# A change to a kernel

A Trainium2 kernel in Tile for eight cores. Each change is traced through the code before it is run; then its result is given, and at the end why.

## The inputs

From the reference program:

~~~python
kernel_name = 'mk_seq_preln_d1_jaxref_r4_45ac32'
~~~

The reference program's inputs, by name, type and shape, before any split over the cores:

~~~text
L0_attn_x: bfloat16 [2, 2048, 256]
L0_attn_W_B: bfloat16 [16, 256]
L0_attn_W_C: bfloat16 [16, 256]
L0_attn_W_dt1: bfloat16 [64, 256]
L0_attn_W_dt2: bfloat16 [256, 64]
L0_attn_b_dt2: bfloat16 [256]
L0_attn_log_A: bfloat16 [256, 16]
L0_attn_D_skip: bfloat16 [256]
L0_ffn_Wr: bfloat16 [256, 8]
L0_ffn_br: bfloat16 [8]
L0_ffn_W1: bfloat16 [8, 256, 1024]
L0_ffn_b1: bfloat16 [8, 1024]
L0_ffn_W2: bfloat16 [8, 1024, 256]
L0_ffn_b2: bfloat16 [8, 256]
~~~

## The kernel

This version passes the check below.

~~~python
from contextlib import ExitStack
import concourse.bass as bass
import concourse.tile as tile
from concourse import mybir
from concourse.kernels.custom_comms.mesh import tile_mesh_allgather_device
A = mybir.ActivationFunctionType
OP = mybir.AluOpType
AX = mybir.AxisListType
F32 = mybir.dt.float32
F16 = mybir.dt.float16
BF = mybir.dt.bfloat16
PSUM = bass.MemoryType.PSUM
GROUP = [list(range(8))]
A2A = "R P S F -> S P R F"
T, D, N, R, E, H = 2048, 256, 16, 64, 8, 1024
NB = 4
TB = T // NB
KB = TB // 128
CAP = 128
QUARTER = ("core_b", "hbm")
def input_shard_spec():
    return {
        "L0_attn_x": ("core_a", None, None),
        "L0_attn_W_dt2": (QUARTER, None),
        "L0_attn_b_dt2": (QUARTER,),
        "L0_attn_log_A": (QUARTER, None),
        "L0_attn_D_skip": (QUARTER,),
    }
def bc(ap, axis, n):
    v = ap.unsqueeze(axis)
    return v.broadcast_to([n if i == axis else d for i, d in enumerate(v.shape)])
def kernel(tc, ins, outs):
    nc = tc.nc
    out = outs[0]
    x = ins["L0_attn_x"]
    V, S, G, PE = nc.vector, nc.scalar, nc.gpsimd, nc.tensor
    with (
        tc.tile_pool(name="const", bufs=1) as cp,
        tc.tile_pool(name="wts", bufs=1) as wp,
        tc.tile_pool(name="keep", bufs=1) as kp,
    ):
        xt = [kp.tile([128, KB, D], BF, name=f"xt{j}") for j in range(NB)]
        xo = [kp.tile([128, KB, 64], BF, name=f"xo{j}") for j in range(NB)]
        wst = cp.tile([96, D], BF, name="wst")
        wd2 = cp.tile([64, R], BF, name="wd2")
        la = cp.tile([128, N], BF, name="la")
        lat = cp.tile([8, 128], BF, name="lat")
        wd2T = cp.tile([65, 128], BF, name="wd2T")
        dsk = cp.tile([64, 1], BF, name="dsk")
        logA = ins["L0_attn_log_A"]
        S.preload_act_table_set("natural_log_exp_and_others")
        xsrc = x[0, :, :].rearrange("(j k p) d -> j p k d", j=NB, p=128)
        nc.sync.dma_start(out=xt[0][:, 0:2], in_=xsrc[0][:, 0:2])
        nc.sync.dma_start(out=xt[0][:, 2:4], in_=xsrc[0][:, 2:4])
        nc.scalar.dma_start(out=wst[0:16, :], in_=ins["L0_attn_W_B"][:, :])
        nc.scalar.dma_start(out=wst[16:32, :], in_=ins["L0_attn_W_C"][:, :])
        nc.scalar.dma_start(out=wst[32:96, :], in_=ins["L0_attn_W_dt1"][:, :])
        nc.scalar.dma_start(out=wd2[:], in_=ins["L0_attn_W_dt2"][:, :])
        nc.scalar.dma_start(out=la[0:64, :], in_=logA[:, :])
        nc.scalar.dma_start(out=la[64:128, :], in_=logA[:, :])
        pid = nc.sync.partition_id()
        dq = pid % 4
        def load_xo(j):
            src = x[0, j * TB:(j + 1) * TB, bass.ds(dq * 64, 64)].rearrange("(k p) d -> p k d", p=128)
            nc.sync.dma_start(out=xo[j][:], in_=src)
        load_xo(0)
        nc.sync.dma_start(out=wd2T[64:65, 0:64], in_=ins["L0_attn_b_dt2"][None, :])
        nc.sync.dma_start(out=wd2T[64:65, 64:128], in_=ins["L0_attn_b_dt2"][None, :])
        nc.sync.dma_start(out=lat[:], in_=logA[:, :].flatten().rearrange("(i p) -> i p", p=128))
        nc.sync.dma_start(out=dsk[:], in_=ins["L0_attn_D_skip"][:].unsqueeze(1))
        nc.sync.dma_start(out=xt[1][:], in_=xsrc[1])
        load_xo(1)
        ones = cp.tile([128, 128], F32, name="ones")
        idf = cp.tile([128, 128], F32, name="idf")
        G.memset(ones[:], 1.0)
        G.affine_select(out=idf[:], in_=ones[:], compare_op=OP.is_equal, fill=0.0, base=0,
                        pattern=[[-1, 128]], channel_multiplier=1)
        idb = cp.tile([128, 128], BF, name="idb")
        idh = cp.tile([128, 128], F16, name="idh")
        nidh = cp.tile([128, 128], F16, name="nidh")
        G.tensor_copy(idh[:], idf[:])
        G.tensor_copy(idb[:], idf[:])
        eps = cp.tile([128, 1], F32, name="eps")
        V.memset(eps[:], 1e-5)
        wbr = cp.tile([128, 2, 128], BF, name="wbr")
        wcr = cp.tile([128, 2, 128], BF, name="wcr")
        wd1T = cp.tile([128, 2, R], BF, name="wd1T")
        selA = cp.tile([128, 64, N], F16, name="selA")
        ysel = cp.tile([128, 8, 128], F16, name="ysel")
        ninv = cp.tile([128, 128], F16, name="ninv")
        d1 = [kp.tile([65, TB], BF, name=f"d1{j}") for j in range(2)]
        for j in range(2):
            V.memset(d1[j][64:65, :], 1.0)
        V.memset(ysel[:], 0.0)
        V.memset(ninv[:], 0.0)
        w_all = [kp.tile([128, 2 + T], F16, name=f"w_all{i}") for i in range(8)]
        for i in range(8):
            G.memset(w_all[i][:, 0:2], 0.0)
        xd = [kp.tile([128, TB], F16, name=f"xd{j}") for j in range(2)]
        x1 = kp.tile([128, NB, D], F32, name="x1")
        xn2 = kp.tile([128, NB, D], F16, name="xn2")
        oh = kp.tile([128, NB, E], F16, name="oh")
        wr = cp.tile([128, 2, E], BF, name="wr")
        wrf = cp.tile([128, 2, E], F32, name="wrf")
        brb = cp.tile([128, E], BF, name="brb")
        iota8 = cp.tile([128, E], F32, name="iota8")
        G.iota(iota8[:], pattern=[[1, E]], base=0, channel_multiplier=0, allow_small_or_imprecise_dtypes=True)
        w1 = wp.tile([128, E, 2, H], BF, name="w1")
        w2 = wp.tile([128, E, 8, D], BF, name="w2")
        b1p = wp.tile([128, H], BF, name="b1p")
        b2p = wp.tile([128, D], BF, name="b2p")
        G.memset(b1p[:], 0.0)
        G.memset(b2p[:], 0.0)
        def load_expert(e):
            nc.sync.dma_start(out=w1[:, e], in_=ins["L0_ffn_W1"][e].rearrange("(k p) h -> p k h", p=128))
            nc.sync.dma_start(out=w2[:, e], in_=ins["L0_ffn_W2"][e].rearrange("(k p) d -> p k d", p=128))
        with (
            tc.tile_pool(name="wk", bufs=2) as wk,
            tc.tile_pool(name="hot", bufs=4) as hot,
            tc.tile_pool(name="ptp", bufs=1, space=PSUM) as ptp,
            tc.tile_pool(name="pdw", bufs=2, space=PSUM) as pdw,
            ExitStack() as sched,
        ):
            sched.enter_context(tc.manual_schedule())
            def wprep1():
                p = ptp.tile([128, 2, 96], BF, name="pw", tag="tp")
                for k in range(2):
                    PE.transpose(p[:, k, :], wst[:, k * 128:(k + 1) * 128], idb[0:96, 0:96])
                S.copy(wd1T[:], p[:, :, 32:96])
                for k in range(2):
                    S.copy(wbr[:, k].rearrange("p (r n) -> p r n", n=N), bc(p[:, k, 0:16], 1, 8))
                for k in range(2):
                    S.copy(wcr[:, k].rearrange("p (r n) -> p r n", n=N), bc(p[:, k, 16:32], 1, 8))
                p = ptp.tile([64, 64], BF, name="pw2", tag="pj", bufs=2)
                PE.transpose(p[:], wd2[:], idb[0:64, 0:64])
                S.copy(wd2T[0:64, 0:128].rearrange("p (a r) -> p a r", a=2), bc(p[:], 1, 2))
            Aq = cp.tile([128, N], F32, name="Aq")
            nA = cp.tile([128, N], F32, name="nA")
            inv = cp.tile([64, N], F32, name="inv")
            Ap = cp.tile([128, 8], F32, name="Ap")
            d8 = cp.tile([128, 8], F32, name="d8")
            def wprep2():
                S.activation(Aq[:], la[:], A.Exp)
                V.tensor_scalar(nA[:], Aq[:], -1.0, None, OP.mult)
                for h in range(2):
                    o = slice(64 * h, 64 * h + 64)
                    V.tensor_tensor(selA[o], bc(idf[o, o], 2, N), bc(nA[o], 1, 64), OP.mult)
            def wprep3():
                G.tensor_scalar(nidh[:], idf[:], -1.0, None, OP.mult)
                p = ptp.tile([128, 8], BF, name="pw4", tag="py")
                PE.transpose(p[:], lat[:], idb[0:8, 0:8])
                S.activation(Ap[:], p[:], A.Exp)
                V.tensor_scalar(Ap[:], Ap[:], -1.0, 1e-8, OP.mult, OP.add)
                V.reciprocal(Ap[:], Ap[:])
                V.tensor_reduce(d8[:], idf[:].rearrange("p (a n) -> p a n", n=N), AX.X, OP.add)
                for i in range(8):
                    G.tensor_scalar(ysel[:, i, 8 * i:8 * i + 8], d8[:], Ap[:, i:i + 1], None, OP.mult)
                V.tensor_scalar(inv[:], Aq[0:64], -1.0, 1e-8, OP.mult, OP.add)
                V.reciprocal(inv[:], inv[:])
                V.tensor_scalar(inv[:], inv[:], -1.0, None, OP.mult)
                p = ptp.tile([16, 64], F32, name="pw3", tag="py")
                PE.transpose(p[:], inv[:], idf[0:64, 0:64])
                S.copy(ninv[0:16, 0:64], p[:])
            blk = [dict() for _ in range(NB)]
            def p0(j, ks):
                B = blk[j]
                if ks[0] == 0:
                    B["st"] = wk.tile([128, KB, 6], F32, name="st")
                    B["mv"] = wk.tile([128, KB, 2], F32, name="mv")
                for k in ks:
                    V.bn_stats(B["st"][:, k], xt[j][:, k])
                for k in ks:
                    V.bn_aggr(B["mv"][:, k], B["st"][:, k])
            def p1(j):
                B = blk[j]
                B["rs"] = rs = wk.tile([128, KB], F32, name="rs")
                B["nm"] = nm = wk.tile([128, KB], F32, name="nm")
                S.activation(rs[:], B["mv"][:, :, 1], A.Ln, bias=eps[:])
                S.activation(rs[:], rs[:], A.Exp, scale=-0.5)
                V.scalar_tensor_tensor(nm[:], B["mv"][:, :, 0], -1.0, rs[:], OP.mult, OP.mult)
            def p2(j):
                B = blk[j]
                B["xn"] = wk.tile([128, KB, D], F16, name="xn")
                B["xon"] = wk.tile([128, KB, 64], F16, name="xon")
                rs, nm = B["rs"], B["nm"]
                for k in range(KB):
                    S.activation(B["xon"][:, k], xo[j][:, k], A.Identity, bias=nm[:, k:k + 1], scale=rs[:, k:k + 1])
                for k in range(KB):
                    if j == 0:
                        V.tensor_scalar(B["xn"][:, k], xt[j][:, k], rs[:, k:k + 1], nm[:, k:k + 1], OP.mult, OP.add)
                    else:
                        S.activation(B["xn"][:, k], xt[j][:, k], A.Identity, bias=nm[:, k:k + 1], scale=rs[:, k:k + 1])
            def p3(j):
                B = blk[j]
                po = ptp.tile([64, TB], F16, name="po", tag="pj", bufs=2)
                for k in range(KB):
                    PE.transpose(po[:, k * 128:(k + 1) * 128], B["xon"][:, k], idh[:])
                B["xoT"] = wk.tile([64, TB], F16, name="xoT")
                S.copy(B["xoT"][:], po[:])
                B["xrep"] = wk.tile([128, 8, TB], F16, name="xrep")
                for i in range(8):
                    nc.sync.dma_start(out=B["xrep"][:, i], in_=bc(B["xoT"][8 * i:8 * i + 8, :], 1, 16))
                pt = ptp.tile([128, 2, TB], F16, name="pt", tag="tp")
                for h in range(2):
                    for k in range(KB):
                        PE.transpose(pt[:, h, k * 128:(k + 1) * 128], B["xn"][:, k, h * 128:(h + 1) * 128], idh[:])
                B["xnT"] = wk.tile([128, 2, TB], F16, name="xnT")
                for h in range(2):
                    (V.tensor_copy if j == 0 and h else S.copy)(B["xnT"][:, h], pt[:, h])
            def loads(j):
                if j + 2 < NB:
                    nc.sync.dma_start(out=xt[j + 2][:], in_=xsrc[j + 2])
                    load_xo(j + 2)
                if j == 0:
                    nc.sync.dma_start(out=wr[:], in_=ins["L0_ffn_Wr"][:, :].rearrange("(k p) e -> p k e", p=128))
                    nc.sync.dma_start(out=brb[:], in_=ins["L0_ffn_br"][:].partition_broadcast(128))
                    nc.sync.dma_start(out=b1p[0:8, :], in_=ins["L0_ffn_b1"][:, :])
                    nc.sync.dma_start(out=b2p[0:8, :], in_=ins["L0_ffn_b2"][:, :])
                    V.tensor_copy(wrf[:], wr[:])
                load_expert(2 * j)
                load_expert(2 * j + 1)
            def p4(j):
                B = blk[j]
                pd = ptp.tile([64, TB], F32, name="pd", tag="pj", bufs=2)
                for k in range(2):
                    PE.matmul(pd[:], wd1T[:, k], B["xnT"][:, k], start=k == 0, stop=k == 1)
                B["d1"] = d1[j % 2]
                S.copy(B["d1"][0:64], pd[:])
            def proj(j, wsrc, name):
                B = blk[j]
                pb = ptp.tile([128, TB], F32, name="pb", tag="pj", bufs=2)
                for k in range(2):
                    PE.matmul(pb[:], wsrc[:, k], B["xnT"][:, k], start=k == 0, stop=k == 1)
                B[name] = wk.tile([128, TB], F16, name=name)
                S.copy(B[name][:], pb[:])
            def p5(j):
                B = blk[j]
                pr = ptp.tile([128, TB], F32, name="pr", tag="tp")
                PE.matmul(pr[:], wd2T[:], B["d1"][:], start=True, stop=True)
                B["xd"] = xd[j % 2]
                ab = wk.tile([128, TB], F32, name="ab")
                S.activation(ab[64:128], pr[64:128], A.Abs)
                S.activation(B["xd"][0:64], pr[0:64], A.Relu)
                S.activation(ab[64:128], ab[64:128], A.Exp, scale=-1.0)
                S.activation(B["xd"][64:128], ab[64:128], A.Ln, bias=1.0)
            def p7(j):
                B = blk[j]
                CB = wk.tile([128, TB], F16, name="CB")
                (V if j == 0 else G).tensor_tensor(CB[:], B["Br"][:], B["Cr"][:], OP.mult)
                B["CB"] = CB
            def p8(j):
                B = blk[j]
                pc = ptp.tile([128, TB], F32, name="pc", tag="tp")
                PE.matmul(pc[:], ninv[:], B["CB"][:], start=True, stop=True)
                B["m"] = wk.tile([64, TB], F16, name="m")
                V.scalar_tensor_tensor(B["m"][:], pc[0:64], dsk[:], B["xoT"][:], OP.add, OP.mult)
            stp = [dict() for _ in range(8 * NB)]
            def st_w(s):
                j, i = divmod(s, 8)
                o = 2 + j * TB
                (V if s < 4 else G).tensor_tensor(w_all[i][:, o:o + TB], blk[j]["xrep"][:, i], blk[j]["Br"][:], OP.mult)
            def st_pa(s):
                j, i = divmod(s, 8)
                pa = pdw.tile([128, TB], F32, name="pa")
                PE.matmul(pa[:], selA[:, 8 * i:8 * i + 8, :].rearrange("p a n -> p (a n)"), blk[j]["xd"][:], start=True, stop=True)
                stp[s]["a"] = hot.tile([128, TB], F32, name="a")
                S.activation(stp[s]["a"][:], pa[:], A.Exp)
            def st_dw(s):
                j, i = divmod(s, 8)
                o = 2 + j * TB
                stp[s]["pw"] = pw = pdw.tile([128, TB], F32, name="pw")
                PE.matmul(pw[:], idh[:], w_all[i][:, o:o + TB], start=True, stop=False)
                PE.matmul(pw[:], nidh[:], w_all[i][:, o - 1:o - 1 + TB], start=False, stop=True)
            def st_scan(s):
                j, i = divmod(s, 8)
                g = wk.tile([128, TB], F16, name=f"g{i}")
                stp[s]["g"] = g
                V.tensor_tensor_scan(g[:], stp[s]["pw"][:], stp[s]["a"][:],
                                     0.0 if j == 0 else stp[s - 8]["g"][:, TB - 1:TB], OP.add, OP.mult)
            def st_q(s):
                j, i = divmod(s, 8)
                stp[s]["q"] = hot.tile([128, TB], F16, name="q")
                (G if i in (2, 5) else V).tensor_tensor(stp[s]["q"][:], stp[s]["g"][:], blk[j]["Cr"][:], OP.mult)
            def st_y(s):
                j, i = divmod(s, 8)
                if i == 0:
                    blk[j]["py"] = ptp.tile([128, TB], F32, name="py", tag="py")
                py = blk[j]["py"]
                PE.matmul(py[:], ysel[:, i], stp[s]["q"][:], start=i == 0, stop=i == 7)
                if i == 0:
                    for k in range(KB):
                        PE.matmul(py[0:64, k * 128:(k + 1) * 128], xo[j][:, k], idb[:], start=False, stop=False, skip_group_check=True)
                    PE.matmul(py[:], idh[0:64, :], blk[j]["m"][:], start=False, stop=False)
            def fin(j):
                B = blk[j]
                snd = wk.tile([64, 8, 64], F16, name="snd")
                S.copy(snd[:].rearrange("p a b -> p (a b)"), B["py"][0:64, :])
                B["snd"] = snd
            def open_a2a(j):
                B = blk[j]
                B["rcv"] = wk.tile([64, 8, 64], F16, name="rcv")
                B["ccx"] = tc.collective(replica_groups=GROUP, shared_outs=[B["rcv"][:]], sems=1)
                B["cc"] = B["ccx"].__enter__()
            def send_a2a(j):
                B = blk[j]
                inc = B["cc"].remote_dma_broadcast_einops(B["rcv"][:], B["snd"][:], remote_sem=B["cc"].sems[0],
                                                          rearrange=A2A)
                B["cc"].wait_inc(B["cc"].sems[0], inc, acquire=[B["rcv"][:]])
                B["ccx"].__exit__(None, None, None)
            def r0(j):
                B = blk[j]
                rp = wk.tile([64, 4, 2, 64], F16, name="rp")
                V.tensor_copy(rp[:], B["rcv"][:].rearrange("p (b q) t -> p q b t", q=4))
                px = ptp.tile([128, D], F16, name="px", tag="tp")
                for c in range(4):
                    PE.transpose(px[:, c * 64:(c + 1) * 64], rp[:, c].rearrange("p b t -> p (b t)"), idh[0:64, 0:64])
                S.copy(x1[:, j], px[:])
            def r1(j):
                B = blk[j]
                st2 = wk.tile([128, 6], F32, name="st2")
                B["mv2"] = mv2 = wk.tile([128, 2], F32, name="mv2")
                B["rs2"] = rs2 = wk.tile([128, 1], F32, name="rs2")
                V.bn_stats(st2[:], x1[:, j])
                V.bn_aggr(mv2[:], st2[:])
                S.activation(rs2[:], mv2[:, 1:2], A.Ln, bias=eps[:])
                S.activation(rs2[:], rs2[:], A.Exp, scale=-0.5)
            def r2(j):
                B = blk[j]
                B["xf"] = xf = wk.tile([128, D], F32, name="xf")
                V.tensor_scalar(xf[:], x1[:, j], B["mv2"][:, 0:1], B["rs2"][:], OP.subtract, OP.mult)
                S.copy(xn2[:, j], xf[:])
                pf = ptp.tile([128, 2, 128], F32, name="pf", tag="tp")
                for k in range(2):
                    PE.transpose(pf[:, k], xf[:, k * 128:(k + 1) * 128], idf[:])
                B["xfT"] = wk.tile([128, 2, 128], F32, name="xfT")
                S.copy(B["xfT"][:], pf[:])
            def r3(j):
                B = blk[j]
                pl = ptp.tile([128, E], F32, name="pl", tag="tp")
                for k in range(2):
                    PE.matmul(pl[:], B["xfT"][:, k], wrf[:, k], start=k == 0, stop=k == 1)
                lg = wk.tile([128, E], F32, name="lg")
                V.tensor_tensor(lg[:], pl[:], brb[:], OP.add)
                mx = wk.tile([128, 8], F32, name="mx")
                mi = wk.tile([128, 8], mybir.dt.uint32, name="mi")
                V.max(mx[:], lg[:])
                V.max_index(mi[:], mx[:], lg[:])
                mf = wk.tile([128, 1], F32, name="mf")
                V.tensor_copy(mf[:], mi[:, 0:1])
                V.tensor_scalar(oh[:, j], iota8[:], mf[:], None, OP.is_equal)
            def route(j):
                return [lambda: r0(j), lambda: r1(j), lambda: r2(j), lambda: r3(j)]
            todo = {}
            def at(s, f, *args):
                todo.setdefault(s, []).append(lambda: f(*args))
            for j in range(NB):
                o = 8 * j
                if j:
                    n = [0, 0, 1, 1, 2, 2, 3, 3, 4, 4, 5, 3] if j == 1 else [o + k for k in (-14, -13, -12, -11, -10, -9, -8, -7, -6, -5, -3, -8)]
                    at(n[0], p0, j, [0, 1])
                    at(n[1], p0, j, [2, 3])
                    at(n[2], p1, j)
                    at(n[3], p2, j)
                    at(n[4], p3, j)
                    at(n[5], p4, j)
                    at(n[6], proj, j, wbr, "Br")
                    at(n[7], p5, j)
                    at(n[8], proj, j, wcr, "Cr")
                    at(n[9], p7, j)
                    at(n[10], p8, j)
                    at(n[11], loads, j)
                at(o + 4, open_a2a, j)
                at(o + 10, fin, j)
                at(o + 11, send_a2a, j)
                at(o + 14, r0, j)
                at(o + 15, r1, j)
                at(o + 16, r2, j)
                at(o + 17, r3, j)
            NS = 8 * NB
            stages = ((3, st_w), (2, st_pa), (1, st_dw), (0, st_scan), (-1, st_q), (-3, st_y))
            p0(0, [0, 1])
            p0(0, [2, 3])
            p1(0)
            p2(0)
            wprep1()
            p3(0)
            p4(0)
            wprep2()
            p5(0)
            proj(0, wbr, "Br")
            st_w(0)
            st_w(1)
            st_pa(0)
            wprep3()
            st_w(2)
            st_dw(0)
            st_pa(1)
            proj(0, wcr, "Cr")
            loads(0)
            todo.setdefault(1, []).extend([lambda: p7(0)])
            todo.setdefault(2, []).extend([lambda: p8(0)])
            for s in range(0, NS + 18):
                for off, f in stages:
                    if max(0, off) <= s + off < NS:
                        f(s + off)
                for f in todo.get(s, []):
                    f()
        with (
            tc.tile_pool(name="mk", bufs=1) as mk,
            tc.tile_pool(name="mw", bufs=2) as mw,
        ):
            iot = mk.tile([128, E * CAP], F16, name="iot")
            G.iota(iot[:], pattern=[[1, E * CAP]], base=0, channel_multiplier=0, allow_small_or_imprecise_dtypes=True)
            iop = mk.tile([128, E], F32, name="iop")
            G.iota(iop[:], pattern=[[CAP, E]], base=0, channel_multiplier=1, allow_small_or_imprecise_dtypes=True)
            ebase = mk.tile([128, E], F32, name="ebase")
            G.iota(ebase[:], pattern=[[CAP, E]], base=0, channel_multiplier=0, allow_small_or_imprecise_dtypes=True)
            tri = mk.tile([128, 128], F16, name="tri")
            onh = mk.tile([128, 128], F16, name="onh")
            V.memset(onh[:], 1.0)
            G.affine_select(out=tri[:], in_=onh[:], compare_op=OP.is_gt, fill=0.0, base=0,
                            pattern=[[1, 128]], channel_multiplier=-1)
            selb = mk.tile([128, E, 128], BF, name="selb")
            V.tensor_copy(selb[:], bc(idf[:, 0:8], 2, 128))
            pos = mk.tile([128, NB, E], F32, name="pos")
            rank = mk.tile([128, NB], F32, name="rank")
            eb = mk.tile([128, NB], F32, name="eb")
            ohT = mk.tile([128, NB, 128], BF, name="ohT")
            V.memset(ohT[:], 0.0)
            with tc.tile_pool(name="pr1", bufs=1, space=PSUM) as pr1:
                pp = pr1.tile([128, NB, E], F32, name="pp")
                for j in range(NB):
                    for k in range(j + 1):
                        PE.matmul(pp[:, j], tri[:] if k == j else onh[:], oh[:, k], start=k == 0, stop=k == j)
                tmp = mk.tile([128, NB, E], F32, name="tmp")
                V.tensor_tensor(tmp[:], pp[:], oh[:], OP.mult)
                V.tensor_reduce(rank[:], tmp[:], AX.X, OP.add)
                V.tensor_tensor(tmp[:], bc(ebase[:], 1, NB), oh[:], OP.mult)
                V.tensor_reduce(eb[:], tmp[:], AX.X, OP.add)
                po2 = pr1.tile([8, NB, 128], F16, name="po2")
                for j in range(NB):
                    PE.transpose(po2[:, j], oh[:, j], idh[:])
                V.tensor_copy(ohT[0:8], po2[:])
                pcn = pr1.tile([128, E], F32, name="pcn")
                for j in range(NB):
                    PE.matmul(pcn[:], onh[:], oh[:, j], start=j == 0, stop=j == NB - 1)
                cmx = mk.tile([128, 1], F32, name="cmx")
                V.tensor_reduce(cmx[:], pcn[:], AX.X, OP.max)
                cmi = mk.tile([128, 1], mybir.dt.int32, name="cmi")
                V.tensor_copy(cmi[:], cmx[:])
            y = mk.tile([128, NB, D], F32, name="y")
            def moe_round(rd):
                dest = mw.tile([128, NB], F32, name="dest")
                ok = mw.tile([128, NB], F32, name="ok")
                rr = mw.tile([128, NB], F32, name="rr")
                V.tensor_scalar(rr[:], rank[:], float(-rd * CAP), None, OP.add)
                V.tensor_scalar(ok[:], rr[:], 0.0, None, OP.is_lt)
                V.tensor_scalar(dest[:], rr[:], float(CAP), None, OP.is_ge)
                V.tensor_tensor(ok[:], ok[:], dest[:], OP.add)
                V.tensor_tensor(dest[:], rr[:], eb[:], OP.add)
                V.scalar_tensor_tensor(dest[:], ok[:], -4096.0, dest[:], OP.mult, OP.add)
                V.tensor_scalar(dest[:], dest[:], -1.0, None, OP.max)
                with tc.tile_pool(name=f"pg{rd}", bufs=2, space=PSUM) as pg:
                    perm = mw.tile([128, NB, E * CAP], F16, name="perm", bufs=1)
                    for j in range(NB):
                        V.tensor_scalar(perm[:, j], iot[:], dest[:, j:j + 1], None, OP.is_equal)
                    db = mw.tile([128, NB, 128], F16, name="db")
                    V.tensor_copy(db[:], bc(dest[:], 2, 128))
                    pdr = pg.tile([128, NB, 128], F32, name="pdr", bufs=1)
                    for j in range(NB):
                        PE.matmul(pdr[:, j], db[:, j], idh[:], start=True, stop=True)
                    drow = mw.tile([128, NB * 128], F16, name="drow")
                    S.copy(drow[:], pdr[:].rearrange("p a b -> p (a b)"))
                    permT = mw.tile([128, E, NB * 128], F16, name="permT", bufs=1)
                    for e in range(E):
                        V.tensor_scalar(permT[:, e], drow[:], iop[:, e:e + 1], None, OP.is_equal)
                    xs = mw.tile([128, 2, E * CAP], BF, name="xs")
                    for s in range(E * CAP // 512):
                        for h in range(2):
                            pxs = pg.tile([128, 512], F32, name="pxs", bufs=1)
                            for j in range(NB):
                                PE.matmul(pxs[:], xn2[:, j, h * 128:(h + 1) * 128], perm[:, j, s * 512:(s + 1) * 512],
                                          start=j == 0, stop=j == NB - 1)
                            (S.copy if h else V.tensor_copy)(xs[:, h, s * 512:(s + 1) * 512], pxs[:])
                    ys = mw.tile([128, E, D], F16, name="ys")
                    for e in range(E):
                        ph = pg.tile([128, 8, CAP], F32, name="ph")
                        for hb in range(8):
                            for k in range(2):
                                PE.matmul(ph[:, hb], w1[:, e, k, hb * 128:(hb + 1) * 128], xs[:, k, e * CAP:(e + 1) * CAP],
                                          start=k == 0, stop=False)
                            PE.matmul(ph[:, hb], b1p[:, hb * 128:(hb + 1) * 128], selb[:, e, 0:CAP], start=False, stop=True)
                        hg = mw.tile([128, 8, CAP], BF, name="hg")
                        S.activation(hg[:], ph[:], A.Gelu)
                        pys = pg.tile([128, D], F32, name="pys", bufs=1)
                        for hb in range(8):
                            PE.matmul(pys[:], hg[:, hb], w2[:, e, hb], start=hb == 0, stop=hb == 7)
                        V.tensor_copy(ys[:, e], pys[:])
                    for j in range(NB):
                        pu = pg.tile([128, D], F32, name="pu", bufs=1)
                        for e in range(E):
                            PE.matmul(pu[:], permT[:, e, j * 128:(j + 1) * 128], ys[:, e], start=e == 0,
                                      stop=(rd > 0 and e == E - 1))
                        if rd == 0:
                            PE.matmul(pu[:], ohT[:, j], b2p[:], start=False, stop=True)
                            V.tensor_tensor(y[:, j], pu[:], x1[:, j], OP.add)
                        else:
                            V.tensor_tensor(y[:, j], pu[:], y[:, j], OP.add)
            moe_round(0)
            yb = mk.tile([128, NB, D], BF, name="yb")
            ev = mk.tile([128, 8, NB, D], BF, name="ev")
            V.tensor_copy(yb[:], y[:])
            tile_mesh_allgather_device(tc, ev[:].rearrange("p r j d -> p r (j d)"), yb[:].rearrange("p j d -> p (j d)"),
                                       "R p f -> S p R f", replica_groups=GROUP)
            for b in range(2):
                for j in range(NB):
                    dst = out[b, j * TB:(j + 1) * TB, :].rearrange("(r i) d -> i r d", r=8)
                    (nc.sync if j % 2 else nc.scalar).dma_start(out=dst, in_=ev[b * 64:(b + 1) * 64, :, j, :])
~~~

## The check

Each version is built for the chip and then run in the instruction-level simulator with its race detector on. The run must end, and the outputs must be finite and agree with the reference within bounds. A version can fail by a data race, a semaphore race, a deadlock, NaN or inf, wrong values, a read of memory that it has not written, or a refusal by the build. The simulator fills memory that was never written with NaN and refuses most reads of bytes that still belong to an earlier tile. Tile gives a tile its slot at its first write; tiles of one tag take their slots in the order in which the code first writes them, while other ready work may be reordered; a deadlock over slots is found when the kernel is built.

## Change 1, to the kernel above

~~~diff
--- before.py
+++ after.py
@@ -2,7 +2,6 @@
 import concourse.bass as bass
 import concourse.tile as tile
 from concourse import mybir
-from concourse.kernels.custom_comms.mesh import tile_mesh_allgather_device
 A = mybir.ActivationFunctionType
 OP = mybir.AluOpType
 AX = mybir.AxisListType
@@ -56,8 +55,7 @@
         nc.scalar.dma_start(out=wst[16:32, :], in_=ins["L0_attn_W_C"][:, :])
         nc.scalar.dma_start(out=wst[32:96, :], in_=ins["L0_attn_W_dt1"][:, :])
         nc.scalar.dma_start(out=wd2[:], in_=ins["L0_attn_W_dt2"][:, :])
-        nc.scalar.dma_start(out=la[0:64, :], in_=logA[:, :])
-        nc.scalar.dma_start(out=la[64:128, :], in_=logA[:, :])
+        nc.scalar.dma_start(out=xt[1][:], in_=xsrc[1])
         pid = nc.sync.partition_id()
         dq = pid % 4
         def load_xo(j):
@@ -68,7 +66,6 @@
         nc.sync.dma_start(out=wd2T[64:65, 64:128], in_=ins["L0_attn_b_dt2"][None, :])
         nc.sync.dma_start(out=lat[:], in_=logA[:, :].flatten().rearrange("(i p) -> i p", p=128))
         nc.sync.dma_start(out=dsk[:], in_=ins["L0_attn_D_skip"][:].unsqueeze(1))
-        nc.sync.dma_start(out=xt[1][:], in_=xsrc[1])
         load_xo(1)
         ones = cp.tile([128, 128], F32, name="ones")
         idf = cp.tile([128, 128], F32, name="idf")
@@ -78,8 +75,10 @@
         idb = cp.tile([128, 128], BF, name="idb")
         idh = cp.tile([128, 128], F16, name="idh")
         nidh = cp.tile([128, 128], F16, name="nidh")
+        G.dma_start(out=la[0:64, :], in_=logA[:, :])
+        G.dma_start(out=la[64:128, :], in_=logA[:, :])
+        G.tensor_copy(idb[:], idf[:])
         G.tensor_copy(idh[:], idf[:])
-        G.tensor_copy(idb[:], idf[:])
         eps = cp.tile([128, 1], F32, name="eps")
         V.memset(eps[:], 1e-5)
         wbr = cp.tile([128, 2, 128], BF, name="wbr")
@@ -141,10 +140,10 @@
             d8 = cp.tile([128, 8], F32, name="d8")
             def wprep2():
                 S.activation(Aq[:], la[:], A.Exp)
-                V.tensor_scalar(nA[:], Aq[:], -1.0, None, OP.mult)
+                G.tensor_scalar(nA[:], Aq[:], -1.0, None, OP.mult)
                 for h in range(2):
                     o = slice(64 * h, 64 * h + 64)
-                    V.tensor_tensor(selA[o], bc(idf[o, o], 2, N), bc(nA[o], 1, 64), OP.mult)
+                    G.tensor_tensor(selA[o], bc(idf[o, o], 2, N), bc(nA[o], 1, 64), OP.mult)
             def wprep3():
                 G.tensor_scalar(nidh[:], idf[:], -1.0, None, OP.mult)
                 p = ptp.tile([128, 8], BF, name="pw4", tag="py")
@@ -184,9 +183,10 @@
                 B["xon"] = wk.tile([128, KB, 64], F16, name="xon")
                 rs, nm = B["rs"], B["nm"]
                 for k in range(KB):
-                    S.activation(B["xon"][:, k], xo[j][:, k], A.Identity, bias=nm[:, k:k + 1], scale=rs[:, k:k + 1])
+                    (V if j < 2 else G).tensor_scalar(B["xon"][:, k], xo[j][:, k], rs[:, k:k + 1], nm[:, k:k + 1],
+                                                      OP.mult, OP.add)
                 for k in range(KB):
-                    if j == 0:
+                    if j < 2:
                         V.tensor_scalar(B["xn"][:, k], xt[j][:, k], rs[:, k:k + 1], nm[:, k:k + 1], OP.mult, OP.add)
                     else:
                         S.activation(B["xn"][:, k], xt[j][:, k], A.Identity, bias=nm[:, k:k + 1], scale=rs[:, k:k + 1])
@@ -232,7 +232,7 @@
                 for k in range(2):
                     PE.matmul(pb[:], wsrc[:, k], B["xnT"][:, k], start=k == 0, stop=k == 1)
                 B[name] = wk.tile([128, TB], F16, name=name)
-                S.copy(B[name][:], pb[:])
+                (V.tensor_copy if j == 0 and name == "Br" else S.copy)(B[name][:], pb[:])
             def p5(j):
                 B = blk[j]
                 pr = ptp.tile([128, TB], F32, name="pr", tag="tp")
@@ -240,9 +240,9 @@
                 B["xd"] = xd[j % 2]
                 ab = wk.tile([128, TB], F32, name="ab")
                 S.activation(ab[64:128], pr[64:128], A.Abs)
-                S.activation(B["xd"][0:64], pr[0:64], A.Relu)
                 S.activation(ab[64:128], ab[64:128], A.Exp, scale=-1.0)
                 S.activation(B["xd"][64:128], ab[64:128], A.Ln, bias=1.0)
+                S.activation(B["xd"][0:64], pr[0:64], A.Relu)
             def p7(j):
                 B = blk[j]
                 CB = wk.tile([128, TB], F16, name="CB")
@@ -356,7 +356,9 @@
             for j in range(NB):
                 o = 8 * j
                 if j:
-                    n = [0, 0, 1, 1, 2, 2, 3, 3, 4, 4, 5, 3] if j == 1 else [o + k for k in (-14, -13, -12, -11, -10, -9, -8, -7, -6, -5, -3, -8)]
+                    n = [o + k for k in (-14, -13, -12, -11, -10, -9, -8, -7, -6, -5, -3, -8)]
+                    if j == 1:
+                        n = [-1, -1, -1, -1, 0, 1, 2, 2, 3, 4, 5, 2]
                     at(n[0], p0, j, [0, 1])
                     at(n[1], p0, j, [2, 3])
                     at(n[2], p1, j)
@@ -380,22 +382,26 @@
             stages = ((3, st_w), (2, st_pa), (1, st_dw), (0, st_scan), (-1, st_q), (-3, st_y))
             p0(0, [0, 1])
             p0(0, [2, 3])
+            wprep1()
+            wprep2()
             p1(0)
             p2(0)
-            wprep1()
             p3(0)
             p4(0)
-            wprep2()
+            p0(1, [0, 1])
+            p0(1, [2, 3])
+            proj(0, wbr, "Br")
             p5(0)
-            proj(0, wbr, "Br")
             st_w(0)
             st_w(1)
+            p1(1)
+            p2(1)
             st_pa(0)
-            wprep3()
-            st_w(2)
             st_dw(0)
             st_pa(1)
+            st_w(2)
             proj(0, wcr, "Cr")
+            wprep3()
             loads(0)
             todo.setdefault(1, []).extend([lambda: p7(0)])
             todo.setdefault(2, []).extend([lambda: p8(0)])
@@ -448,7 +454,17 @@
                 V.tensor_reduce(cmx[:], pcn[:], AX.X, OP.max)
                 cmi = mk.tile([128, 1], mybir.dt.int32, name="cmi")
                 V.tensor_copy(cmi[:], cmx[:])
+            yb = [mk.tile([128, D], BF, name=f"yb{j}") for j in range(NB)]
+            ev = [mk.tile([128, 8, D], BF, name=f"ev{j}") for j in range(NB)]
             y = mk.tile([128, NB, D], F32, name="y")
+            def gather(cc, j):
+                V.tensor_copy(yb[j][:], y[:, j])
+                inc = cc.remote_dma_broadcast_einops(ev[j][:], yb[j][:], remote_sem=cc.sems[j],
+                                                     repeat="R p f -> S p R f")
+                cc.wait_inc(cc.sems[j], inc, acquire=[ev[j][:]])
+                for b in range(2):
+                    dst = out[b, j * TB:(j + 1) * TB, :].rearrange("(r i) d -> i r d", r=8)
+                    (nc.sync if b else nc.scalar).dma_start(out=dst, in_=ev[j][b * 64:(b + 1) * 64])
             def moe_round(rd):
                 dest = mw.tile([128, NB], F32, name="dest")
                 ok = mw.tile([128, NB], F32, name="ok")
@@ -506,13 +522,7 @@
                             V.tensor_tensor(y[:, j], pu[:], x1[:, j], OP.add)
                         else:
                             V.tensor_tensor(y[:, j], pu[:], y[:, j], OP.add)
-            moe_round(0)
-            yb = mk.tile([128, NB, D], BF, name="yb")
-            ev = mk.tile([128, 8, NB, D], BF, name="ev")
-            V.tensor_copy(yb[:], y[:])
-            tile_mesh_allgather_device(tc, ev[:].rearrange("p r j d -> p r (j d)"), yb[:].rearrange("p j d -> p (j d)"),
-                                       "R p f -> S p R f", replica_groups=GROUP)
-            for b in range(2):
+            with tc.collective(replica_groups=GROUP, shared_outs=[e[:] for e in ev], sems=NB) as cc:
+                moe_round(0)
                 for j in range(NB):
-                    dst = out[b, j * TB:(j + 1) * TB, :].rearrange("(r i) d -> i r d", r=8)
-                    (nc.sync if j % 2 else nc.scalar).dma_start(out=dst, in_=ev[b * 64:(b + 1) * 64, :, j, :])
+                    gather(cc, j)
~~~

### Trace

1. The hunks in order.
- Import of `tile_mesh_allgather_device` removed.
- The two `la` loads leave the scalar queue, and `xt[1]` is loaded there. The `xt[1]` load on `nc.sync` is removed.
- The `la[0:64]` and `la[64:128]` loads are now issued on `G`. `idb` is cast before `idh`.
- `wprep2`: `nA` and `selA` are written by `G`.
- `p2`: `xon` is made by `V` for j<2 and by `G` otherwise. `xn` is made by `V` for j<2.
- `proj`: the copy of `Br` for j=0 moves to `V`.
- `p5`: the Relu into `xd[0:64]` moves last.
- The `todo` slots of j=1 become `[-1, -1, -1, -1, 0, 1, 2, 2, 3, 4, 5, 2]`.
- The prologue is reordered: `wprep1`, `wprep2` early, `p0/p1/p2(1)` inserted, `wprep3` moved behind `st_dw(0)`, `st_pa(1)`, `st_w(2)` and `proj(0, wcr, "Cr")`.
- `yb` and `ev` become four tiles each, with `gather(cc, j)` on `cc.sems[j]`.
- The tail opens one `tc.collective(..., sems=NB)` around `moe_round(0)` and the four gathers.

2. Is the removed import still used? The only call, at the tail, is removed too. Closed.

3. Who writes `la` and `xt[1]`? `G.dma_start` fills `la[0:64]` and `la[64:128]`, all 128 partitions, and its first reader is `S.activation(Aq[:], la[:], A.Exp)` in `wprep2`, later in the text. `xt[1]` has one load, before `p0(1, [0, 1])`. No cast or transpose is involved: `la` is BF and `lat`, from the same source, was loaded without a cast on `nc.sync`. Tile derives the semaphores from these accesses. Closed.

4. `wprep2` on `G`: are the operands legal? `Aq`, `nA`, `idf` and `selA` are SBUF tiles of `cp`; PSUM, which GpSimd cannot touch, is absent. For h=1 all three operands start at partition 64. `nA` is written and then read by the same engine; each Q7 core reads the partitions it wrote itself, and Tile orders the pair anyway. `selA` is complete before `st_pa(0)`. Closed.

5. `p2` for j=0, 1, 2: `xo`, `xt`, `rs`, `nm` are SBUF and the scalars are F32 `[128, 1]`. `mult` then `add` with `rs`, `nm` equals Identity with scale and bias. For j=2, `G` reads `xo[2]`, in SBUF. `xon` and `xn` have 2 slots: j=0 and j=1 take them, and the third is written by `p2(2)` at s=16-11=5, while `p3(0)` (prologue) has read the first. Closed.

6. `proj` on `V` reads PSUM `pb` and writes F16 in SBUF, one PSUM input, legal. In `p5` the Relu writes partitions 0:64 and the Ln 64:128, disjoint halves; `st_pa` comes after both. Closed.

7. Does anything of block 1 get lost at slot -1? The loop is `for s in range(0, NS + 18)`, so `todo[-1]` never runs. It holds `p0(1,[0,1])`, `p0(1,[2,3])`, `p1(1)` and `p2(1)`, and the prologue calls each exactly once. Then p3 at 0, p4 at 1, Br and p5 at 2, loads at 2, Cr at 3, p7 at 4, p8 at 5. `st_w(8)` runs at s=5 (Br since 2), `st_pa(8)` at 6 (`xd[1]` since 2), `st_q(8)` at 9 and `st_y(8)` at 11. All after their writers. Closed.

8. PSUM tags in the prologue. Banks: `tp` 1, `pj` 2, `py` 1, `pa` 2, `pw` 2, total 8, as before. `tp`: wprep1's `pw`, then `pt`, then `pr`, each evacuated in its own function. `pj`: `pw2`, `po`, `pd`, `pb`, `pb`, each copied out at once. `py`: `pw4`, `pw3` in `wprep3`, then the first `st_y` at s=3. No cycle over slots.

9. `wprep3` moved. What does it write, and who reads that first?
- `ysel`: read by `st_y(0)` at s=3, after.
- `ninv`: read by `p8(0)` at s=2, after.
- `Ap`, `d8`, `inv`: private. It reads `Aq`, written by `wprep2`, which runs earlier.
- `nidh`: `G.tensor_scalar(nidh[:], idf[:], -1.0, None, OP.mult)`. Its reader is `PE.matmul(pw[:], nidh[:], w_all[i][:, o - 1:o - 1 + TB], start=False, stop=True)` in `st_dw`.

The new prologue is `st_pa(0)`, `st_dw(0)`, `st_pa(1)`, `st_w(2)`, `proj(0, wcr, "Cr")`, `wprep3()`. So `st_dw(0)` is traced before `nidh` is written. The old prologue had `wprep3()` then `st_w(2)`, `st_dw(0)`.

10. Is `nidh` written anywhere else? At the top there is `nidh = cp.tile([128, 128], F16, name="nidh")` with no write; the casts after it fill `idb` and `idh` only. `V.memset` covers `ysel` and `ninv`, not `nidh`. `wprep1` and `wprep2` do not touch it. The write in `wprep3` is the only one.

11. Can the order be repaired by the scheduler? Dependencies follow the traced access order: a read before a write yields write-after-read, so the `G` write must wait for the matmul. The block is also under `tc.manual_schedule()`. Under every schedule, the matmul of `st_dw(0)` reads 128x128 F16 elements of `nidh` with no writer. Those bytes hold NaN in the simulator; the stationary operand being NaN would make `pw` NaN and, through `st_scan(0)`, `g`. The read of unwritten bytes comes before any NaN result.

12. Remaining: tail. `gather` writes `yb[j]` from `y[:, j]`, sends with `cc.sems[j]`, j=0..3, and `sems=NB` gives 4. Each wait is on its own semaphore, so no two transfers share one. `ev[j]` is `[128, 8, D]`, and the output read `ev[j][b * 64:(b + 1) * 64]` has shape `[64, 8, 256]`, matching `dst`. The four `ev` tiles hold 4*8*256*2 = 16384 bytes per partition, the same as the old single one. `moe_round` allocates its own pools inside the collective with none of its semaphores. The builder's details of the collective are not printed; nothing shown contradicts it.

13. Weighing: one fault, certain on every schedule and early in the run: `st_dw(0)` uses `nidh` ahead of `wprep3`, its only writer. Every other new access has a writer before it. A builder that refuses the use of an unwritten tile, or a checker that reports only the resulting NaN, would name it differently, but the event itself is a read of never-written memory. The forecast is that the version fails in that way.

Verdict before the run: it reads memory that it has not written, or goes out of bounds (chance of passing: 3 in 100).

### Result

The version read memory that it had not written, or went out of bounds.

~~~text
concourse.bass_interp.WorkerFailure: Worker process crashed during simulation: 1 (exit code 1), 2 (exit code 1), 3 (exit code 1), 4 (exit code 1), 5 (exit code 1), 6 (exit code 1), 7 (exit code 1), 8 (exit code 1)
Worker 1 raised RuntimeError: Attempt to read data for sbuf tensor nidh_139 (id: 24) accessed memory that's uninitialized
(The other workers' errors are in this exception's `raised`, and on stderr.)
~~~

## Trying a fix

Steps 9 to 11 of the trace found this fault: nidh_139 is the `nidh` tile that `st_dw(0)` reads before `wprep3`, its only writer. Worker 1 names it, and all eight workers crashed. The negated identity must be written before the prologue; placing it beside the `idh` cast leaves the postponed `wprep3` in place.

~~~diff
--- before.py
+++ after.py
@@ -80,4 +80,5 @@
         G.tensor_copy(idb[:], idf[:])
         G.tensor_copy(idh[:], idf[:])
+        G.tensor_scalar(nidh[:], idf[:], -1.0, None, OP.mult)
         eps = cp.tile([128, 1], F32, name="eps")
         V.memset(eps[:], 1e-5)
@@ -146,5 +147,4 @@
                     G.tensor_tensor(selA[o], bc(idf[o, o], 2, N), bc(nA[o], 1, 64), OP.mult)
             def wprep3():
-                G.tensor_scalar(nidh[:], idf[:], -1.0, None, OP.mult)
                 p = ptp.tile([128, 8], BF, name="pw4", tag="py")
                 PE.transpose(p[:], lat[:], idb[0:8, 0:8])
~~~

The write of `nidh` needs only `idf`, which `G.affine_select` has filled by then, and now precedes every `st_dw`. The tile and its size stay the same, so no space or slot count changes. `ysel` and `ninv` are still filled before `st_y(0)` at s=3 and `p8(0)` at s=2. The remaining risk is a fault that the early crash hid, chiefly in the four-semaphore collective around `moe_round(0)`; its sends and waits look consistent, so a pass is likely. Chance of passing: 88 in 100.

The patched version passed the check.

The run confirms that the early write cures the fault in the simulator; the patched version was not run on a chip. `wprep3` keeps its new place with the rest of its work, and only the negation leaves it. The cause's "must be written before the prologue" is too strong: the write has only to come before `st_dw(0)`, which is itself called in the prologue.

## Why change 1 failed

By the check's rule, a matmul's read of never-written memory fails. A dependency follows the order in which the code makes its accesses, so a write placed after the read waits for it and cannot supply its data. Before the change, calling `wprep3()` ahead of `st_dw(0)` protected these lines.

A chip (not run) would be harmed. It would multiply by leftover SBUF bytes, spoiling `pw` for step 0. `g` of step 0 would then be wrong, and its last column seeds step 8 through `stp[s - 8]["g"]`, and so on to steps 16 and 24. The later `st_dw` calls come after the write.

The trace in hindsight. Step 9 decided it, with steps 10 and 11.

Step 4 is false in "each Q7 core reads the partitions it wrote itself". `nA` is written from partition 0, but for h=1 the operands of the `selA` multiply start at partition 64. Core 0 then handles 64 to 79, which core 4 wrote in `nA`. The pair needs the wait that Tile supplies, which the step also names.

The slot numbers of steps 5 and 7, the 8 banks of step 8 and the 16384 bytes of step 12 recount correctly. Step 12 leaned on collective details that are not printed. The patched version contains the same tail and passed, which settles that doubt for the simulator.

To carry over. When a setup function is moved later in a prologue, list every tile it writes and find the first reader of each in the new call order, including readers called once by hand ahead of the main loop.
